# A change to a kernel

A Trainium2 kernel in raw Bass. Each change is traced through the code before it is run; then its result is given, and at the end why.

## The inputs

From the reference program:

~~~python
kernel_name = 'mk_perceiver_d2_seqx_r4_a836a7'
~~~

The reference program's inputs, by name, type and shape:

~~~text
x: float32 [4, 256, 256]
ctx_1024: float32 [4, 4096, 256]
mask_1x1xSxS2_fk1: float32 [1, 1, 256, 4096]
L0_xattn_wq: float32 [256, 256]
L0_xattn_bq: float32 [256]
L0_xattn_wk: float32 [256, 256]
L0_xattn_bk: float32 [256]
L0_xattn_wv: float32 [256, 256]
L0_xattn_bv: float32 [256]
L0_xattn_wo: float32 [256, 256]
L0_xattn_bo: float32 [256]
L0_attn_Wqk: float32 [256, 256]
L0_attn_Wv: float32 [256, 256]
L0_attn_Wo: float32 [256, 256]
L0_attn_tau: float32 [16, 1, 1]
L0_ffn_Wg: float32 [256, 8]
L0_ffn_W_in: float32 [8, 256, 1024]
L0_ffn_W_out: float32 [8, 512, 256]
L1_xattn_Wq: float32 [256, 512]
L1_xattn_Wk: float32 [256, 512]
L1_xattn_Wv: float32 [256, 512]
L1_xattn_Wo: float32 [512, 256]
L1_xattn_bo: float32 [256]
L1_attn_norm_w: float32 [256]
L1_attn_Wq: float32 [256, 256]
L1_attn_Wk: float32 [256, 128]
L1_attn_Wv: float32 [256, 128]
L1_attn_Wo: float32 [256, 256]
L1_attn_gate: float32 []
L1_attn_log_temperature: float32 []
L1_ffn_w1: float32 [1024, 256]
L1_ffn_b1: float32 [1024]
L1_ffn_w2: float32 [256, 1024]
L1_ffn_b2: float32 [256]
~~~

## The kernel

This version passes the check below. Parts that the changes do not touch are left out, as marked.

~~~python
from contextlib import ExitStack, contextmanager
import concourse.bass as bass
from concourse import mybir
F32 = mybir.dt.float32
BF16 = mybir.dt.bfloat16
U32 = mybir.dt.uint32
ALU = mybir.AluOpType
ACT = mybir.ActivationFunctionType
AX = mybir.AxisListType
P = 128
D = 256
KT = D // P
B = 4
S = 256
QT = S // P
N = B * S
NT = N // P
S2 = 4096
CH = 512
TPC = CH // P
PAIRS = S2 // CH // 2
UNITS = 16
NEG = -1.0e30
LOWEST = -3.0e38
# ... lines 25 to 30 left out
    def sem(self, name):
        self.held.append(self.stack.enter_context(self.nc.semaphore(name)))
        return self.held[-1]
# ... lines 34 to 39 left out
                def _(pool):
                    for held in self.held:
                        pool.sem_clear(held)
# ... lines 43 to 48 left out
        def _(pool):
            pool.memset(ident[:], 0.0).then_inc(cleared, 1)
            pool.memset(ones[:], 1.0).then_inc(cleared, 1)
            pool.wait_ge(cleared, 2)
            pool.affine_select(out=ident[:], in_=ident[:], compare_op=ALU.not_equal, fill=1.0, base=0,
                               pattern=[[-1, P]], channel_multiplier=1).then_inc(made, 1)
            pool.wait_ge(made, 1)
            pool.tensor_copy(identb[:], ident[:]).then_inc(made, 1)
        @block.sync
        def _(sp):
            sp.dma_start(x_rows.ap(), x_in.rearrange("b s d -> (b s) d")).then_inc(copied, 16)
            sp.wait_ge(copied, 16)
# ... lines 61 to 72 left out
        block = s.enter_context(nc.Block())
        @block.sync
        def _(sp):
            sp.dma_start(x[:], x_rows.ap().rearrange("(t p) d -> p t d", p=P)).then_inc(x_loaded, 16)
# ... lines 77 to 101 left out
        def _(pe):
            for t in range(NT):
                pe.wait_ge(normed, t + 1)
                for k in range(KT):
                    mm = pe.transpose(ps[t][:, k * P:(k + 1) * P], xn[:, t, k * P:(k + 1) * P], ident[:])
                mm.then_inc(turned, 1)
        @block.scalar
        def _(act):
            act.wait_ge(stats, 2 * NT + 1)
            act.activation(std[:], var[:], ACT.Sqrt).then_inc(root, 1)
            for t in range(NT):
                act.wait_ge(turned, t + 1)
                act.activation(xnT[:, :, t * P:(t + 1) * P],
                               ps[t][:, 0:D].rearrange("p (k n) -> p k n", k=KT), ACT.Copy).then_inc(kept, 1)
            act.wait_ge(kept, NT)
def split_queries(c, xnT, w_q, b_q, scale, HD, qs, tag, prefetch=None, q_max=None):
    nc = c.nc
    G = HD // P
    w_loaded, q_ready, q_cut, q_left, q_stored = (c.sem(tag + n) for n in
                                                  ("w_loaded", "q_ready", "q_cut", "q_left", "q_stored"))
    with ExitStack() as s:
        w = s.enter_context(nc.sbuf_tensor(tag + "w", [P, KT, HD], F32))
        bias = s.enter_context(nc.sbuf_tensor(tag + "bias", [P, G], F32))
        q = s.enter_context(nc.sbuf_tensor(tag + "q", [P, G, N], F32))
        rest = s.enter_context(nc.sbuf_tensor(tag + "rest", [P, G, N], F32))
        parts = s.enter_context(nc.sbuf_tensor(tag + "parts", [P, 3, G, N], BF16))
        ps = [s.enter_context(nc.psum_tensor(f"{tag}ps{i}", [P, 512], F32)) for i in range(8)]
        block = s.enter_context(nc.Block())
# ... lines 130 to 132 left out
        def _(sp):
            sp.dma_start(w[:], w_q.rearrange("(k p) n -> p k n", p=P)).then_inc(w_loaded, 16)
            if b_q is not None:
                sp.dma_start(bias[:], b_q.rearrange("(g p) -> p g", p=P),
                             allow_slow_non_contiguous=True).then_inc(w_loaded, 16)
            for i, part_of in enumerate((1, 3, 4)):
                sp.wait_ge(q_cut, part_of * G)
                sp.dma_start(qs.ap()[i].rearrange("(g p) n -> p g n", p=P), parts[:, i]).then_inc(q_stored, 16)
            sp.wait_ge(q_stored, 48)
        @block.tensor
        def _(pe):
            pe.wait_ge(w_loaded, loads)
            for g in range(G):
                for half in range(halves):
                    for k in range(KT):
                        mm = pe.matmul(ps[(g * halves + half) % 8][:], w[:, k, g * P:(g + 1) * P],
                                       xnT[:, k, half * 512:(half + 1) * 512], start=k == 0, stop=k == KT - 1)
                    mm.then_inc(q_ready, 1)
        @block.scalar
        def _(act):
            if prefetch is not None:
                prefetch(act)
            act.wait_ge(w_loaded, loads)
            for g in range(G):
                for half in range(halves):
                    act.wait_ge(q_ready, g * halves + half + 1)
                    act.activation(q[:, g, half * 512:(half + 1) * 512], ps[(g * halves + half) % 8][:],
                                   ACT.Identity, bias=bias[:, g:g + 1] if b_q is not None else 0.0).then_inc(q_left, 1)
# ... lines 161 to 179 left out
LAST = S2 - 2 * CH
def scale_mask(c, m, mask_in, lo, hi, short, bias_qk, bias_kq, ident, tag):
# ... lines 182 to 184 left out
    with ExitStack() as s:
        mT = s.enter_context(nc.sbuf_tensor(tag + "mT", [P, KEYS, S], F32))
        ps = [s.enter_context(nc.psum_tensor(f"{tag}ps{i}", [P, 512], F32)) for i in range(8)]
        block = s.enter_context(nc.Block())
# ... lines 189 to 196 left out
        def _(sp):
            def run():
                sp.wait_ge(scaled, QT)
                sp.dma_start(bias_qk.ap()[:, lo:hi].rearrange("(i p) k -> p i k", p=P), m[:, :, lo:hi]).then_inc(stored, 16)
                sp.wait_ge(kept, KEYS // 2)
                sp.dma_start(bias_kq.ap()[lo:hi].rearrange("(t p) q -> p t q", p=P), mT[:]).then_inc(stored, 16)
                sp.wait_ge(stored, 32)
            where_needed(sp, run)
        @block.vector
        def _(dve):
            def run():
                dve.wait_ge(mask_in, 16)
                for i in range(QT):
                    dve.tensor_scalar(m[:, i, lo:hi], m[:, i, lo:hi], -1.0e9, None, ALU.mult).then_inc(scaled, 1)
            where_needed(dve, run)
# ... lines 212 to 224 left out
        def _(act):
            def run():
                for t in range(0, KEYS, 2):
                    act.wait_ge(turned, t + 2)
                    act.activation(mT[:, t:t + 2, :], ps[t // 2 % 8][:].rearrange("p (t q) -> p t q", t=2),
                                   ACT.Copy).then_inc(kept, 1)
            where_needed(act, run)
def survey(c, m, mask_in, lead, lead_in, w_k, b_k, q_max, dh, short, ident, tag):
    nc = c.nc
    w_in, step, turned = c.sem(tag + "w_in"), c.sem(tag + "step"), c.sem(tag + "turned")
    with ExitStack() as s:
        def sb(n, shape, dt=F32):
            return s.enter_context(nc.sbuf_tensor(tag + n, shape, dt))
        wk, bk = sb("wk", [P, KT * D]), sb("bk", [1, D])
        low, part, pack, most, row, term = (sb("low", [P, 2 * QT]), sb("part", [P, B]), sb("pack", [P, 8]),
                                            sb("most", [8, 1]), sb("row", [1, 8]), sb("term", [1, 8]))
        ps = [s.enter_context(nc.psum_tensor(f"{tag}ps{i}", [P, 512], F32)) for i in range(2)]
        block = s.enter_context(nc.Block())
        @block.sync
        def _(sp):
            sp.dma_start(wk[:].rearrange("p (k n) -> p k n", k=KT), w_k.rearrange("(k p) n -> p k n", p=P)).then_inc(w_in, 16)
            sp.dma_start(bk[:], b_k.rearrange("(a n) -> a n", a=1)).then_inc(w_in, 16)
        @block.tensor
        def _(pe):
            pe.wait_ge(step, 4)
            pe.transpose(ps[0][0:8, 0:P], pack[:], ident[:]).then_inc(turned, 1)
            pe.wait_ge(step, 5)
            pe.transpose(ps[1][0:1, 0:8], most[:], ident[0:8, 0:8]).then_inc(turned, 1)
# ... lines 253 to 292 left out
def cross_attention(c, H, ctx, w_k, b_k, w_v, qs, k_rows, v_rows, o_rows, sum_rows, bias_qk, bias_kq, short,
# ... lines 294 to 297 left out
    dh = 16 if small else 64
    HD = H * dh
    G = HD // P
    VW = dh + 1 if small else dh
    HV = H * VW
    VU = G
    TPV = TPC // VU
    UM = H * QT
    SETS = H * TPC // 4
    HS = 4 if small else 2
    TS = 4 // HS
    SLOT_K, SLOT_Q = (0, 0, 1, 1, 0, 2), (0, 1, 0, 1, 2, 0)
    KQ = 6 * dh if small else P
    STEPS = "tkkvv" if small else "tkkvkvkvv"
    ACT_STEPS = "kksvsv" if small else "kksvskvskvsv"
    POOL_STEPS = "rrtt" if small else "rrttrtrt"
    NPARTS = 3 if small else 2
    ND = 6 if small else 4
    NDQ = 6 if small else 8
    NDO = 1 if small else 2
    ONE, M0, S0 = 16, 2 * UM, 2 * SETS
    def sem(n):
        return c.sem(tag + n)
    w_loaded, ones_set, ones_put = sem("w_loaded"), sem("ones_set"), sem("ones_put")
    ctx_in, q_in, max_in, o_out, k_out = sem("ctx_in"), sem("q_in"), sem("max_in"), sem("o_out"), sem("k_out")
    bias_in, v_out, v_in, biasT_in = ([sem(f"{n}{u}") for u in range(2)] for n in
                                      ("bias_in", "v_out", "v_in", "biasT_in"))
    keys_in = [[sem(f"keys_in{u}{half}") for half in range(2)] for u in range(2)]
    ctx_turned, ctxT_kept = sem("ctx_turned"), sem("ctxT_kept")
    k_made, k_kept, k_half, k_rest, k_cut2, k_cut3 = (sem(n) for n in
                                                      ("k_made", "k_kept", "k_half", "k_rest", "k_cut2", "k_cut3"))
    v_made, v_kept = sem("v_made"), sem("v_kept")
    scored, reduced, folded, best_reset = sem("scored"), sem("reduced"), sem("folded"), sem("best_reset")
    negated, max_turned, max_cut, acc_reset = sem("negated"), sem("max_turned"), sem("max_cut"), sem("acc_reset")
    out_reset, set_scored, biased, probs, used = (sem(n) for n in ("out_reset", "set_scored", "biased", "probs", "used"))
    summed, sums_made, o_kept = sem("summed"), sem("sums_made"), sem("o_kept")
    LOADS = 32 if b_k is None else 48
    def choose(eng, run):
        if short is None:
# ... lines 337 to 345 stand in the diff
        eng.sem_inc(settled[n], 1)
    with ExitStack() as s:
        def sb(n, shape, dt=F32):
            return s.enter_context(nc.sbuf_tensor(tag + n, shape, dt))
        keys = sb("keys", [P, PAIRS, 2 * UNITS, CH], BF16)
        query = sb("query", [P, H if small else 3 * H, S], BF16)
        ctx_sb = sb("ctx_sb", [P, TPC, D])
        ctxT = sb("ctxT", [P, KT, CH])
        work = sb("work", [P, 4096])
        value = [sb(f"value{u}", [P, TPC, HV]) for u in range(2)]
        v_stage = [sb(f"v_stage{u}", [P, TPV, H, VW]) for u in range(2)]
        wk, wv = sb("wk", [P, KT, HD]), sb("wv", [P, KT, HD])
        bk = sb("bk", [P, G])
        best, best_c, neg = sb("best", [P, UM]), sb("best_c", [P, UM]), sb("neg", [P, UM])
        neg_rest, neg_parts = sb("neg_rest", [UM, P]), sb("neg_parts", [UM, 3, P], BF16)
        if masked:
            bias = [sb(f"bias{u}", [P, QT, CH]) for u in range(2)]
            biasT = [sb(f"biasT{u}", [P, TPC, S]) for u in range(2)]
            junk = [sb(f"junk{u}", [P, CH], BF16) for u in range(2)]
# ... lines 365 to 367 left out
        kf = [work[:, g * CH:(g + 1) * CH] for g in range(2)]
        rest = [work[:, (2 + g) * CH:(3 + g) * CH] for g in range(2)]
        kparts = work[:, 2048:4096].bitcast(BF16)[:, 0:NPARTS * G * CH].rearrange("p (i g n) -> p i g n", i=NPARTS, g=G)
        out_sb = value[0][:].rearrange("p t c -> p (t c)")[:, 0:1024]
        sum_sb = None if small else value[0][:].rearrange("p t c -> p (t c)")[:, 1024:2048]
        slot = [work[:, i * 1024:(i + 1) * 1024] for i in range(4)]
        bank = [s.enter_context(nc.psum_tensor(f"{tag}bank{i}", [P, 512], F32)) for i in range(4)]
        duo = [s.enter_context(nc.psum_tensor(f"{tag}duo{i}", [P, 1024], F32)) for i in range(2)]
        quad = [duo[i // 2][:, i % 2 * 512:i % 2 * 512 + 512] for i in range(4)]
        block = s.enter_context(nc.Block())
        @block.sync
        def _(sp):
            sp.dma_start(wk[:], w_k.rearrange("(k p) n -> p k n", p=P)).then_inc(w_loaded, 16)
# ... lines 381 to 389 left out
            def run(lo):
# ... lines 391 to 399 left out
                with sp.Fori(0, B) as b:
# ... lines 401 to 422 left out
                    def store_chunk(p, u):
# ... lines 424 to 429 left out
                        def store_keys(half):
# ... lines 431 to 442 left out
                            else:
                                for part in range(2):
                                    for odd in range(2):
                                        to, at = dh * (1 - odd), u * UNITS + half * 8 + 2 * odd + part
                                        sp.dma_start(keys[to:to + dh, bass.ds(p, 1), at:u * UNITS + half * 8 + 8:4, :]
                                                     .rearrange("d p h n -> d (p h) n"),
                                                     kparts[dh * odd:dh * odd + dh, part, gs]).then_inc(keys_in[u][half], 16)
# ... lines 450 to 465 left out
                    sp.wait_ge(max_cut, b * 4 + 4)
                    for i in range(3):
                        row = query[KQ + i:KQ + i + 1] if small else shift[i:i + 1]
                        sp.dma_start(row.rearrange("o h (i q) -> o (h i) q", i=QT), neg_parts[:, i, :]).then_inc(max_in, 16)
                    for i in range(2):
                        sp.wait_ge(v_out[i], b * (CHUNKS * VU * 8) + (CHUNKS * VU * 8 + ONE))
                    sp.wait_ge(o_out, b * (NDO * 16) + ONE)
                    settle(sp, "sp")
                    with sp.Fori(lo, PAIRS) as p:
                        n = b * CHUNKS + (p - lo) * 2
                        for u in range(2):
                            sp.wait_ge(used, n * SETS + (u * SETS - SETS + S0))
                            rows = bass.ds(b * S2 + p * 2 * CH + u * CH, CH)
                            sp.dma_start(value[u][:], v_rows.ap()[rows, :].rearrange("(t k) c -> k t c", k=P)).then_inc(v_in[u], 16)
                            if masked:
                                sp.dma_start(biasT[u][:], bias_kq.ap()[bass.ds(p * 2 * CH + u * CH, CH), :]
                                             .rearrange("(t k) q -> k t q", k=P)).then_inc(biasT_in[u], 16)
                    sp.wait_ge(o_kept, b + 1 + ONE)
                    sp.dma_start(o_rows.ap()[bass.ds(b, 1)].rearrange("b p n -> (b p) n"), out_sb).then_inc(o_out, 16)
                    if not small:
                        sp.dma_start(sum_rows.ap()[bass.ds(b, 1)].rearrange("b p n -> (b p) n"), sum_sb).then_inc(o_out, 16)
            choose(sp, run)
            sp.wait_ge(o_out, B * NDO * 16 + ONE)
        @block.gpsimd
        def _(pool):
            if small:
                pool.memset(work[96:128, 0:2048].bitcast(BF16), 1.0).then_inc(ones_set, 1)
                for u in range(2):
                    pool.wait_ge(ones_set, u + 1)
                    pool.memset(v_stage[u][:], 1.0).then_inc(ones_set, 1)
            else:
                pool.memset(onesb[:], 1.0).then_inc(ones_set, 1)
                pool.wait_ge(ones_set, 1)
                pool.memset(shift[:], 0.0).then_inc(ones_set, 1)
            pool.sem_inc(k_rest, ONE)
            def run(lo):
                PAIRS_RUN = PAIRS - lo
                CHUNKS = 2 * PAIRS_RUN
                with pool.Fori(0, B) as b:
                    pool.wait_ge(ctx_turned, b * CHUNKS + ONE)
                    pool.dma_start(ctx_sb[:], ctx[bass.ds(b, 1), lo * 2 * CH:lo * 2 * CH + CH, :]
                                   .rearrange("b (t k) c -> k (b t) c", k=P)).then_inc(first_in, 16)
                    if not small:
                        pool.wait_ge(o_kept, b + ONE)
# ... lines 510 to 513 left out
                    with pool.Fori(lo, PAIRS) as p:
                        for u in range(2):
                            m = (b * CHUNKS + (p - lo) * 2) * G + u * G
                            def finished(before):
                                step, g = before
                                if not small and step == "r":
                                    pool.wait_ge(k_rest, m + (g + 1 + ONE))
                                elif not small:
                                    pool.wait_ge(k_cut3, m + (g + 1))
                            def first_rest(g):
                                pool.wait_ge(k_kept, m + (g + 1 + ONE))
# ... lines 525 to 734 left out
                    def make_keys(p, u, g):
                        n = counted(p)
                        pe.wait_ge(ctxT_kept, n + (u + 1))
                        pe.wait_ge(k_kept, n * G + (u * G + g - 1 + ONE))
                        for k in range(KT):
                            mm = pe.matmul(bank[2 + g % 2][:], wk[:, k, g * P:(g + 1) * P], ctxT[:, k, :],
                                           start=k == 0, stop=k == KT - 1)
                        mm.then_inc(k_made, 1)
# ... lines 743 to 851 left out
def project_heads(c, H, o_rows, sum_rows, b_v, w_o, b_o, x_rows, ones, tag):
# ... lines 853 to 859 left out
    with ExitStack() as s:
        def sb(n, shape, dt=F32):
            return s.enter_context(nc.sbuf_tensor(tag + n, shape, dt))
# ... lines 863 to 873 left out
        ps = [s.enter_context(nc.psum_tensor(f"{tag}ps{i}", [P, 512], F32)) for i in range(8)]
        block = s.enter_context(nc.Block())
# ... lines 876 to 907 left out
        def _(pe):
# ... lines 909 to 915 left out
            for t in range(NT):
                pe.wait_ge(normed, 2 * (t // QT) + 2)
                if small and t == 0:
                    pe.wait_ge(inverted, 2 * B)
                for g in range(4):
                    at = g * S + t % QT * P
# ... lines 922 to 924 left out
        def _(dve):
# ... lines 926 to 932 left out
            for i in range(2 * B):
                cols = slice(i % 2 * 512, i % 2 * 512 + 512)
                dve.wait_ge(inverted, i + 1)
                if small:
                    dve.tensor_tensor(inv[:, i // 2, cols], inv[:, i // 2, cols], o[:, i // 2, cols],
                                      ALU.mult).then_inc(inverted, 1)
                    dve.wait_ge(inverted, 2 * B + i + 1)
                    for g in range(i % 2 * 2, i % 2 * 2 + 2):
                        ins = dve.tensor_scalar(on[:, i // 2, g * S:(g + 1) * S], inv[:, i // 2, g * S:(g + 1) * S],
                                                bv[:, g:g + 1], None, ALU.add)
                    ins.then_inc(normed, 1)
                else:
                    dve.tensor_tensor(on[:, i // 2, cols], inv[:, i // 2, cols], o[:, i // 2, cols],
                                      ALU.mult).then_inc(normed, 1)
            dve.wait_ge(x_in, 16)
# ... lines 948 to 953 stand in the diff
    w_in, picks, tau_col = c.sem(tag + "w_in"), c.sem(tag + "picks"), c.sem(tag + "tau_col")
    qk_made, qk_kept, v_made, v_kept = (c.sem(tag + n) for n in ("qk_made", "qk_kept", "v_made", "v_kept"))
    gram_made, step, norms, exped, mixed, mix_kept = (c.sem(tag + n) for n in
                                                     ("gram_made", "step", "norms", "exped", "mixed", "mix_kept"))
    x_in, projected, added, stored = (c.sem(tag + n) for n in ("x_in", "projected", "added", "stored"))
    GB = B * KT
    with ExitStack() as s:
        def sb(n, shape, dt=F32):
            return s.enter_context(nc.sbuf_tensor(tag + n, shape, dt))
        wqk, wv, wo = sb("wqk", [P, KT, D]), sb("wv", [P, KT, D]), sb("wo", [P, KT, D])
        tau_sb = sb("tau_sb", [16, 1])
        pick = sb("pick", [16, D])
        tau_c = sb("tau_c", [P, KT])
        same = sb("same", [P, P])
        off = sb("off", [P, P])
# ... lines 969 to 976 left out
        ps = [s.enter_context(nc.psum_tensor(f"{tag}ps{i}", [P, 512], F32)) for i in range(8)]
        block = s.enter_context(nc.Block())
        @block.sync
        def _(sp):
            for w, src in ((wqk, w_qk), (wv, w_v), (wo, w_o)):
                sp.dma_start(w[:], src.rearrange("(k p) n -> p k n", p=P)).then_inc(w_in, 16)
            sp.dma_start(tau_sb[:], tau.rearrange("h a b -> h (a b)")).then_inc(w_in, 16)
            sp.dma_start(x[:], x_rows.ap().rearrange("(t p) d -> p t d", p=P)).then_inc(x_in, 16)
            sp.wait_ge(added, NT)
            sp.dma_start(x_rows.ap().rearrange("(t p) d -> p t d", p=P), x[:]).then_inc(stored, 16)
            sp.wait_ge(stored, 16)
        @block.gpsimd
        def _(pool):
            pool.memset(pick[:], 1.0).then_inc(picks, 1)
            pool.wait_ge(picks, 1)
            pool.affine_select(out=pick[:], in_=pick[:], compare_op=ALU.is_ge, fill=0.0, base=0,
                               pattern=[[1, D]], channel_multiplier=-DH).then_inc(picks, 1)
            pool.wait_ge(picks, 2)
            pool.affine_select(out=pick[:], in_=pick[:], compare_op=ALU.is_ge, fill=0.0, base=DH - 1,
                               pattern=[[-1, D]], channel_multiplier=DH).then_inc(picks, 1)
# ... lines 997 to 1109 left out
    w_in, built, logits, step, exped, counted = (c.sem(tag + n) for n in
                                                 ("w_in", "built", "logits", "step", "exped", "counted"))
    with ExitStack() as s:
        def sb(n, shape, dt=F32):
            return s.enter_context(nc.sbuf_tensor(tag + n, shape, dt))
# ... lines 1115 to 1125 left out
        g2, den, rden, part = sb("g2", [P, 2, NT]), sb("den", [P, NT]), sb("rden", [P, NT]), sb("part", [P, 2, NT, E])
        ps = [s.enter_context(nc.psum_tensor(f"{tag}ps{i}", [P, 512], F32)) for i in range(2)]
        block = s.enter_context(nc.Block())
        @block.sync
        def _(sp):
            sp.dma_start(wg[:], w_g.rearrange("(k p) n -> p k n", p=P)).then_inc(w_in, 16)
        @block.gpsimd
        def _(pool):
            pool.memset(upto[:], 1.0).then_inc(built, 1)
            pool.memset(onesb[:], 1.0).then_inc(built, 1)
            for e in range(E):
                pool.memset(iota[:, e:e + 1], float(e)).then_inc(built, 1)
            pool.wait_ge(built, 2 + E)
            pool.affine_select(out=upto[:], in_=upto[:], compare_op=ALU.is_ge, fill=0.0, base=0,
                               pattern=[[1, P]], channel_multiplier=-1).then_inc(built, 1)
# ... lines 1141 to 1156 left out
        def _(act):
            act.wait_ge(step, 3)
            act.activation(pr[:], lg[:], ACT.Exp).then_inc(exped, 1)
# ... lines 1160 to 1223 left out
    ONE = 16
    x_in, w_loaded, hidden, gelued, gated, out_made, added, stored = (
        c.sem(tag + n) for n in ("x_in", "w_loaded", "hidden", "gelued", "gated", "out_made", "added", "stored"))
    win_in, wout_in = ([c.sem(f"{tag}{n}{u}") for u in range(2)] for n in ("win_in", "wout_in"))
    with ExitStack() as s:
        def sb(n, shape, dt=F32):
            return s.enter_context(nc.sbuf_tensor(tag + n, shape, dt))
# ... lines 1231 to 1236 left out
        block = s.enter_context(nc.Block())
# ... lines 1238 to 1279 left out
        def _(act):
            with act.Fori(0, E // 2) as e:
                for i in range(2 * HIDS):
                    act.wait_ge(hidden, e * (2 * HIDS) + (i + 1))
                    act.wait_ge(gated, e * (2 * HIDS) + (i - 1 + ONE))
                    act.activation(ga[i % 2][:], ps[2 * (i % 2)][:], ACT.Gelu).then_inc(gelued, 1)
# ... lines 1286 to 1319 left out
    H, KV, DH = 4, 2, 64
    NQK = (H + KV) * DH
    w_in, x_in, step, rooted, spread, scaled = (c.sem(tag + n) for n in
                                               ("w_in", "x_in", "step", "rooted", "spread", "scaled"))
    masks, qkv_made, qkv_kept, turned, kept = (c.sem(tag + n) for n in ("masks", "qkv_made", "qkv_kept", "turned", "kept"))
    scored, masked, maxed, exped, p_turned, p_kept = (c.sem(tag + n) for n in
                                                     ("scored", "masked", "maxed", "exped", "p_turned", "p_kept"))
    mixed, o_normed, o_turned, o_kept, projected, blended, added, stored = (
        c.sem(tag + n) for n in ("mixed", "o_normed", "o_turned", "o_kept", "projected", "blended", "added", "stored"))
    with ExitStack() as s:
        def sb(n, shape, dt=F32):
            return s.enter_context(nc.sbuf_tensor(tag + n, shape, dt))
# ... lines 1332 to 1343 left out
        top, bias, total, inv = (sb(n, [P, NT, H]) for n in ("top", "bias", "total", "inv"))
# ... lines 1345 to 1348 left out
        duo = [s.enter_context(nc.psum_tensor(f"{tag}duo{i}", [P, 1024], F32)) for i in range(3)]
        mixp = s.enter_context(nc.psum_tensor(tag + "mixp", [P, 512], F32))
        outp = s.enter_context(nc.psum_tensor(tag + "outp", [P, 512], F32))
        block = s.enter_context(nc.Block())
# ... lines 1353 to 1370 left out
        def _(pool):
            pool.memset(cmask[:], 0.0).then_inc(masks, 1)
            pool.wait_ge(masks, 1)
            for i in range(QT):
                pool.affine_select(out=cmask[:, i, :], in_=cmask[:, i, :], compare_op=ALU.is_ge, fill=NEG, base=i * P,
                                   pattern=[[-1, S]], channel_multiplier=1).then_inc(masks, 1)
# ... lines 1377 to 1542 left out
    w_in, x_in, wstep, summed, step, rooted = (c.sem(tag + n) for n in ("w_in", "x_in", "wstep", "summed", "step", "rooted"))
# ... lines 1544 to 1546 left out
    h_turned, h_kept, down_made, added, stored, hstep, biased = (
        c.sem(tag + n) for n in ("h_turned", "h_kept", "down_made", "added", "stored", "hstep", "biased"))
    with ExitStack() as s:
        def sb(n, shape, dt=F32):
            return s.enter_context(nc.sbuf_tensor(tag + n, shape, dt))
# ... lines 1552 to 1561 left out
        junk = [sb(f"junk{i}", [P, F]) for i in range(2)]
# ... lines 1563 to 1570 left out
        block = s.enter_context(nc.Block())
# ... lines 1572 to 1752 left out
def perceiver(nc, a, out, stages=range(1, 7)):
    with ExitStack() as stack:
# ... lines 1755 to 1757 left out
        o_rows = nc.dram_tensor("o_rows", [B, P, 1024], F32, kind="Internal")
        sum_rows = nc.dram_tensor("sum_rows", [B, P, 1024], F32, kind="Internal")
        q0 = nc.dram_tensor("q0", [3, 256, N], BF16, kind="Internal")
        q1 = nc.dram_tensor("q1", [3, 512, N], BF16, kind="Internal")
        k0 = nc.dram_tensor("k0", [2, 3, 256, CH], BF16, kind="Internal")
        v0 = nc.dram_tensor("v0", [B * S2, 16 * 17], F32, kind="Internal")
        v1 = nc.dram_tensor("v1", [B * S2, 8 * 64], F32, kind="Internal")
        bias_qk = nc.dram_tensor("bias_qk", [S, S2], F32, kind="Internal")
        bias_kq = nc.dram_tensor("bias_kq", [S2, S], F32, kind="Internal")
        ident = stack.enter_context(nc.sbuf_tensor("ident", [P, P], F32))
# ... lines 1768 to 1771 left out
        def normed(s, tag):
            xn = s.enter_context(nc.sbuf_tensor(tag + "xn", [P, NT, D], F32))
            xnT = s.enter_context(nc.sbuf_tensor(tag + "xnT", [P, KT, N], F32))
            layer_norm(c, x_rows, xn, xnT, ident, tag)
            return xn, xnT
        if 1 in stages:
            with c.stage():
                short = stack.enter_context(nc.sbuf_tensor("short", [1, 1], mybir.dt.int32))
                with ExitStack() as s:
                    mask_in, lead_in = c.sem("mask_in"), [c.sem(f"lead_in{b}") for b in range(B)]
                    m = s.enter_context(nc.sbuf_tensor("m", [P, QT, S2], F32))
                    lead = [s.enter_context(nc.sbuf_tensor(f"lead{b}", [P, LAST // P * D], F32)) for b in range(B)]
                    q_max = s.enter_context(nc.sbuf_tensor("q_max", [P, 1], F32))
                    def prefetch(act):
                        act.dma_start(m[:], a["mask_1x1xSxS2_fk1"][0, 0].rearrange("(i p) k -> p i k", p=P)).then_inc(mask_in, 16)
                        for b in range(B):
                            act.dma_start(lead[b][:], a["ctx_1024"][b, 0:LAST].rearrange("(p t) c -> p (t c)", p=P)
                                          ).then_inc(lead_in[b], 16)
                    with ExitStack() as t:
                        _, xnT = normed(t, "n0_")
                        split_queries(c, xnT, a["L0_xattn_wq"], a["L0_xattn_bq"], 0.25, 256, q0, "q0_", prefetch, q_max[:])
# ... lines 1793 to 1798 stand in the diff
        if 2 in stages:
            with c.stage(), ExitStack() as s:
                _, xnT = normed(s, "n1_")
                channel_attention(c, xnT, a["L0_attn_Wqk"], a["L0_attn_Wv"], a["L0_attn_Wo"], a["L0_attn_tau"], x_rows,
                                  ident, ones, "ch_")
        if 3 in stages:
            with c.stage(), ExitStack() as s:
                _, xnT = normed(s, "n2_")
                gate = s.enter_context(nc.sbuf_tensor("gate", [P, NT, 8], F32))
                onesb = s.enter_context(nc.sbuf_tensor("onesb", [P, P], BF16))
                route(c, xnT, a["L0_ffn_Wg"], gate, ones, onesb, "r_")
                experts(c, xnT, gate, a["L0_ffn_W_in"], a["L0_ffn_W_out"], x_rows, "e_")
        if 4 in stages:
            with c.stage():
                with ExitStack() as s:
                    _, xnT = normed(s, "n3_")
                    split_queries(c, xnT, a["L1_xattn_Wq"], None, 0.125, 512, q1, "q1_")
                cross_attention(c, 8, a["ctx_1024"], a["L1_xattn_Wk"], None, a["L1_xattn_Wv"], q1, None, v1, o_rows,
# ... lines 1817 to 1849 left out
~~~

## The check

Each version is built for the chip and then run in the instruction-level simulator with its race detector on. The run must end, and the outputs must be finite and agree with the reference within bounds. A version can fail by a data race, a semaphore race, a deadlock, NaN or inf, wrong values, a read of memory that it has not written, or a refusal by the build. The simulator fills memory that was never written with NaN and refuses most reads of bytes that still belong to an earlier tile. The race detector takes semaphore waits and drains, with what follows from them, as order. Queue order serves between TensorE's matmuls and transposes, except in the row-tile case below; on another engine it does not order a compute instruction's write after an earlier compute instruction's read, whatever the distance. It also counts as data races, when nothing orders them, two engines on one PSUM bank and 32-partition quadrant, reads included; two matmuls from different row tiles of one tiling mode into one bank and quadrant; and two Pool instructions in which different Q7 cores both read or both write the same 16 partitions, the cores being counted from each operand's start partition. A wait on an engine's compute instruction covers its earlier compute instructions. Most reads of SBUF or PSUM bytes last written under another tensor's name are refused, padding included.

## Change 1, to the kernel above

~~~diff
--- before.py
+++ after.py
@@ -337,9 +337,7 @@
             run(0)
         else:
             last_only = eng.value_load(short[0:1, 0:1], min_val=0, max_val=1)
-            with eng.If(last_only == 1):
-                run(PAIRS - 1)
-            with eng.Else():
+            with eng.If(last_only == 0):
                 run(0)
     settled = {n: sem("settled_" + n) for n in ("sp", "dve", "pe", "pool")}
     def settle(eng, n):
@@ -948,6 +946,342 @@
             for t in range(NT):
                 dve.wait_ge(projected, t + 1)
                 dve.tensor_tensor(x[:, t, :], ps[t][:, 0:D], x[:, t, :], ALU.add).then_inc(added, 1)
+def short_attention(c, ctx, w_k, b_k, w_v, qs, k_rows, v_rows, o_rows, bias_qk, bias_kq, short, ident, tag):
+    nc = c.nc
+    H, dh = 16, 16
+    HD = H * dh
+    G = HD // P
+    VW = dh + 1
+    HV = H * VW
+    VU = 2
+    TPV = TPC // VU
+    UM = H * QT
+    SETS = H * TPC // 4
+    SLOT_K, SLOT_Q = (0, 0, 1, 1, 0, 2), (0, 1, 0, 1, 2, 0)
+    KQ = 6 * dh
+    ND = 6
+    STEPS, ACT_STEPS = "tkkvv", "kksvsv"
+    EARLY, GAP = 3, 2
+    ONE, M0, S0 = 16, 2 * UM, 2 * SETS
+    def sem(n):
+        return c.sem(tag + n)
+    w_loaded, ones_set, ones_put, bias_in = sem("w_loaded"), sem("ones_set"), sem("ones_put"), sem("bias_in")
+    ctx_in, q_in, max_in, o_out, biasT_in = (sem(n) for n in ("ctx_in", "q_in", "max_in", "o_out", "biasT_in"))
+    v_out, v_in = ([sem(f"{n}{u}") for u in range(2)] for n in ("v_out", "v_in"))
+    keys_in = [[sem(f"keys_in{u}{half}") for half in range(2)] for u in range(2)]
+    ctx_turned, ctxT_kept, k_out = sem("ctx_turned"), sem("ctxT_kept"), sem("k_out")
+    k_made, k_kept, k_rest, k_cut2, k_cut3 = (sem(n) for n in ("k_made", "k_kept", "k_rest", "k_cut2", "k_cut3"))
+    v_made, v_kept, scored, reduced, folded = (sem(n) for n in ("v_made", "v_kept", "scored", "reduced", "folded"))
+    max_turned, max_cut, out_reset, set_scored = (sem(n) for n in ("max_turned", "max_cut", "out_reset", "set_scored"))
+    biased, probs, used, o_kept = (sem(n) for n in ("biased", "probs", "used", "o_kept"))
+    settled = {n: sem("settled_" + n) for n in ("sp", "dve")}
+    def settle(eng, n):
+        eng.sem_inc(settled[n], 1)
+    def where_short(eng, run):
+        last_only = eng.value_load(short[0:1, 0:1], min_val=0, max_val=1)
+        with eng.If(last_only == 1):
+            run()
+    with ExitStack() as s:
+        def sb(n, shape, dt=F32):
+            return s.enter_context(nc.sbuf_tensor(tag + n, shape, dt))
+        keys = sb("keys", [P, B, 2 * UNITS, CH], BF16)
+        query = sb("query", [P, B, H, S], BF16)
+        room = sb("room", [P, 2 * TPC * HV])
+        ctx_sb = room[:, 0:TPC * D].rearrange("p (t c) -> p t c", t=TPC)
+        ctxT = room[:, TPC * D:2 * TPC * D].rearrange("p (k n) -> p k n", k=KT)
+        value = [room[:, u * TPC * HV:(u + 1) * TPC * HV].rearrange("p (t c) -> p t c", t=TPC) for u in range(2)]
+        work = sb("work", [P, 4096])
+        kf = [work[:, g * CH:(g + 1) * CH] for g in range(2)]
+        rest = [work[:, (2 + g) * CH:(3 + g) * CH] for g in range(2)]
+        kparts = work[:, 2048:4096].bitcast(BF16)[:, 0:3 * G * CH].rearrange("p (i g n) -> p i g n", i=3, g=G)
+        slot = [work[:, i * 1024:(i + 1) * 1024] for i in range(4)]
+        stage = sb("stage", [P, 2 * TPV * HV])
+        v_stage = [stage[:, u * TPV * HV:(u + 1) * TPV * HV].rearrange("p (t h w) -> p t h w", t=TPV, h=H) for u in range(2)]
+        out_sb = stage[:, 0:1024]
+        bias_sb = sb("bias_sb", [P, 2, 2 * CH])
+        bias = [bias_sb[:, u, :].rearrange("p (i k) -> p i k", i=QT) for u in range(2)]
+        biasT = [bias_sb[:, u, :].rearrange("p (t q) -> p t q", t=TPC) for u in range(2)]
+        wk, wv, bk = sb("wk", [P, KT, HD]), sb("wv", [P, KT, HD]), sb("bk", [P, G])
+        junk = [sb(f"junk{u}", [P, CH], BF16) for u in range(2)]
+        best = sb("best", [P, 2, UM])
+        neg = sb("neg", [P, B, UM])
+        neg_rest, neg_parts = sb("neg_rest", [P, P]), sb("neg_parts", [P, 3, P], BF16)
+        bank = [s.enter_context(nc.psum_tensor(f"{tag}bank{i}", [P, 512], F32)) for i in range(4)]
+        duo = [s.enter_context(nc.psum_tensor(f"{tag}duo{i}", [P, 1024], F32)) for i in range(2)]
+        quad = [duo[i // 2][:, i % 2 * 512:i % 2 * 512 + 512] for i in range(4)]
+        block = s.enter_context(nc.Block())
+        @block.sync
+        def _(sp):
+            def store_chunk(b, u):
+                n = b * 2 + u
+                def store_keys(half):
+                    sp.wait_ge(k_cut2, n * G + half + 1)
+                    sp.wait_ge(k_cut3, n * G + half + 1)
+                    rows = k_rows.ap()[u, :, half * P:(half + 1) * P, :]
+                    sp.dma_start(rows.rearrange("i k n -> k i n"), kparts[:, :, half]).then_inc(k_out, 16)
+                    sp.wait_ge(k_out, n * 32 + (half * 16 + 16))
+                    at = u * UNITS + half * 8
+                    for i, part in enumerate(SLOT_K):
+                        sp.dma_start(keys[i * dh:(i + 1) * dh, bass.ds(b, 1), at:at + 8, :].rearrange("d b h n -> d (b h) n"),
+                                     rows[part].rearrange("(h d) n -> d h n", d=dh)).then_inc(keys_in[u][half], 16)
+                store_keys(0)
+                store_keys(1)
+                for v in range(VU):
+                    sp.wait_ge(v_kept, n * VU + (v + 1 + ONE))
+                    rows = bass.ds(b * S2 + (LAST + u * CH + v * TPV * P), TPV * P)
+                    sp.dma_start(v_rows.ap()[rows, :].rearrange("(t k) c -> k t c", k=P),
+                                 v_stage[v % 2].rearrange("p t h w -> p t (h w)")).then_inc(v_out[v % 2], 16)
+            def run():
+                for half in range(2):
+                    sp.sem_inc(keys_in[1][half], ONE)
+                for v in range(2):
+                    sp.sem_inc(v_out[v], ONE)
+                sp.dma_start(ctx_sb, ctx[0, LAST:LAST + CH].rearrange("(t k) c -> k t c", k=P)).then_inc(ctx_in, 16)
+                sp.dma_start(wk[:], w_k.rearrange("(k p) n -> p k n", p=P)).then_inc(w_loaded, 16)
+                sp.dma_start(wv[:], w_v.rearrange("(k p) n -> p k n", p=P)).then_inc(w_loaded, 16)
+                sp.dma_start(bk[:], b_k.rearrange("(g p) -> p g", p=P), allow_slow_non_contiguous=True).then_inc(w_loaded, 16)
+                for u in range(2):
+                    sp.dma_start(bias[u], bias_qk.ap()[:, LAST + u * CH:LAST + (u + 1) * CH]
+                                 .rearrange("(i q) k -> q i k", q=P)).then_inc(bias_in, 16)
+                for b in range(B):
+                    for i, part in enumerate(SLOT_Q):
+                        sp.dma_start(query[i * dh:(i + 1) * dh, b, :, :],
+                                     qs.ap()[part, :, b * S:(b + 1) * S].rearrange("(h d) q -> d h q", d=dh)).then_inc(q_in, 16)
+                store_chunk(0, 0)
+                store_chunk(0, 1)
+                sp.wait_ge(ones_set, 3)
+                for b in range(B):
+                    for at in range(0, 2 * UNITS, 8):
+                        if b or at:
+                            sp.dma_start(keys[KQ:KQ + 3, b, at:at + 8, :], keys[KQ:KQ + 3, 0, 0:8, :]).then_inc(ones_put, 16)
+                with sp.Fori(1, B) as b:
+                    for u in range(2):
+                        store_chunk(b, u)
+                sp.wait_ge(max_cut, 4)
+                for i in range(3):
+                    sp.dma_start(query[KQ + i:KQ + i + 1].rearrange("o b h (i q) -> o (b h i) q", i=QT),
+                                 neg_parts[:, i, :]).then_inc(max_in, 16)
+                for u in range(2):
+                    sp.dma_start(biasT[u], bias_kq.ap()[LAST + u * CH:LAST + (u + 1) * CH, :]
+                                 .rearrange("(t k) q -> k t q", k=P)).then_inc(biasT_in, 16)
+                for v in range(2):
+                    sp.wait_ge(v_out[v], 2 * B * 16 + ONE)
+                with sp.Fori(0, B) as b:
+                    for u in range(2):
+                        sp.wait_ge(used, b * (2 * SETS) + (u * SETS - SETS + S0))
+                        rows = bass.ds(b * S2 + (LAST + u * CH), CH)
+                        sp.dma_start(value[u], v_rows.ap()[rows, :].rearrange("(t k) c -> k t c", k=P)).then_inc(v_in[u], 16)
+                    sp.wait_ge(o_kept, b + 1 + ONE)
+                    sp.dma_start(o_rows.ap()[bass.ds(b, 1)].rearrange("b p n -> (b p) n"), out_sb).then_inc(o_out, 16)
+                sp.wait_ge(o_out, B * 16 + ONE)
+            where_short(sp, run)
+        @block.gpsimd
+        def _(pool):
+            def run():
+                for u in range(2):
+                    pool.memset(v_stage[u], 1.0).then_inc(ones_set, 1)
+                    pool.wait_ge(ones_set, u + 1)
+                pool.memset(keys[KQ:P, 0, 0:8, :], 1.0).then_inc(ones_set, 1)
+                pool.wait_ge(ones_set, 3)
+                with pool.Fori(0, B) as b:
+                    for u in range(2):
+                        m = b * (2 * G) + u * G
+                        for g in range(G):
+                            pool.wait_ge(k_kept, m + (g + 1 + ONE))
+                            pool.tensor_tensor(rest[g], kf[g], kparts[:, 0, g], ALU.subtract).then_inc(k_rest, 1)
+                        for g in range(G):
+                            pool.wait_ge(k_cut2, m + (g + 1))
+                            pool.tensor_tensor(kparts[:, 2, g], rest[g], kparts[:, 1, g], ALU.subtract).then_inc(k_cut3, 1)
+            where_short(pool, run)
+        @block.scalar
+        def _(act):
+            def make_chunk(b, u, following):
+                n = b * 2 + u
+                act.wait_ge(ctx_turned, n + 1)
+                if following is not None:
+                    fb, fu = following
+                    act.dma_start(ctx_sb, ctx[bass.ds(fb, 1), LAST + fu * CH:LAST + (fu + 1) * CH, :]
+                                  .rearrange("b (t k) c -> k (b t) c", k=P)).then_inc(ctx_in, 16)
+                for k in range(KT):
+                    ins = act.activation(ctxT[:, k, :], bank[k][:], ACT.Copy)
+                ins.then_inc(ctxT_kept, 1)
+                for x, step in enumerate(ACT_STEPS):
+                    g = ACT_STEPS[:x].count(step)
+                    if step == "k":
+                        act.wait_ge(k_made, n * G + g + 1)
+                        act.wait_ge(k_rest, n * G + (g - 1 + ONE))
+                        act.wait_ge(keys_in[1 - u][g], b * (ND * 16) + (ND * 16 if u == 1 else ONE))
+                        act.activation(kf[g], bank[2 + g][:], ACT.Identity, bias=bk[:, g:g + 1])
+                        act.activation(kparts[:, 0, g], bank[2 + g][:], ACT.Identity, bias=bk[:, g:g + 1]).then_inc(k_kept, 1)
+                    elif step == "s":
+                        act.wait_ge(k_rest, n * G + (g + 1 + ONE))
+                        act.activation(kparts[:, 1, g], rest[g], ACT.Copy).then_inc(k_cut2, 1)
+                    else:
+                        act.wait_ge(v_made, n * VU + g + 1)
+                        act.wait_ge(v_out[g], n * 16 + ONE)
+                        act.activation(v_stage[g][:, :, :, 0:dh], bank[g][:].rearrange("p (t h w) -> p t h w", t=TPV, h=H),
+                                       ACT.Copy).then_inc(v_kept, 1)
+            def run():
+                act.sem_inc(k_kept, ONE)
+                act.sem_inc(v_kept, ONE)
+                act.sem_inc(k_rest, ONE)
+                act.sem_inc(o_out, ONE)
+                act.sem_inc(o_kept, ONE)
+                act.wait_ge(w_loaded, 48)
+                act.wait_ge(ones_set, 2)
+                with act.Fori(0, B - 1) as b:
+                    make_chunk(b, 0, (b, 1))
+                    make_chunk(b, 1, (b + 1, 0))
+                make_chunk(B - 1, 0, (B - 1, 1))
+                make_chunk(B - 1, 1, None)
+                with act.Fori(0, B) as b:
+                    for i in range(2 * SETS):
+                        act.wait_ge(biased, b * (2 * SETS) + (i + 1 + S0))
+                        act.activation(slot[i % 4], slot[i % 4], ACT.Exp).then_inc(probs, 1)
+                    act.wait_ge(used, b * (2 * SETS) + (2 * SETS + S0))
+                    act.wait_ge(o_out, b * 16 + ONE)
+                    act.activation(out_sb[:, 0:512], bank[0][:], ACT.Copy)
+                    act.activation(out_sb[:, 512:1024], bank[1][:], ACT.Copy).then_inc(o_kept, 1)
+            where_short(act, run)
+        @block.vector
+        def _(dve):
+            def run():
+                dve.sem_inc(reduced, M0)
+                dve.sem_inc(biased, S0)
+                dve.wait_ge(bias_in, 32)
+                with dve.Fori(0, B) as b:
+                    for u in range(2):
+                        n = b * (2 * UM) + u * UM
+                        for i in range(UM):
+                            dve.wait_ge(scored, n + (i + 1))
+                            dve.wait_ge(reduced, n + (i - 1 + M0))
+                            settle(dve, "dve")
+                            dve.tensor_tensor_reduce(junk[i % 2][:], quad[i % 4], bias[u][:, i % QT, :], 1.0, LOWEST,
+                                                     ALU.add, ALU.max, best[:, u, i:i + 1]).then_inc(reduced, 1)
+                    dve.wait_ge(reduced, b * (2 * UM) + (2 * UM + M0))
+                    mine = neg[:, bass.ds(b, 1), :].rearrange("p b i -> p (b i)")
+                    dve.tensor_tensor(mine, best[:, 0, :], best[:, 1, :], ALU.max).then_inc(folded, 1)
+                    dve.wait_ge(folded, b + 1)
+                dve.tensor_scalar(neg[:], neg[:], -1.0, None, ALU.mult).then_inc(folded, 1)
+                dve.wait_ge(max_turned, 1)
+                dve.tensor_copy(neg_parts[:, 0, :], quad[0][:, 0:P]).then_inc(max_cut, 1)
+                dve.wait_ge(max_cut, 1)
+                dve.tensor_tensor(neg_rest[:], quad[0][:, 0:P], neg_parts[:, 0, :], ALU.subtract).then_inc(max_cut, 1)
+                dve.wait_ge(max_cut, 2)
+                dve.tensor_copy(neg_parts[:, 1, :], neg_rest[:]).then_inc(max_cut, 1)
+                dve.wait_ge(max_cut, 3)
+                dve.tensor_tensor(neg_parts[:, 2, :], neg_rest[:], neg_parts[:, 1, :], ALU.subtract).then_inc(max_cut, 1)
+                dve.wait_ge(biasT_in, 32)
+                dve.wait_ge(v_kept, 2 * B * VU + ONE)
+                with dve.Fori(0, B) as b:
+                    for i in range(2 * SETS):
+                        u, at = i // SETS, i % SETS
+                        dve.wait_ge(set_scored, b * (2 * SETS) + (i + 1))
+                        dve.wait_ge(used, b * (2 * SETS) + (i - 3 + S0))
+                        dve.tensor_tensor(slot[i % 4].rearrange("p (h q) -> p h q", h=4),
+                                          duo[i % 2][:].rearrange("p (h q) -> p h q", h=4),
+                                          biasT[u][:, at // 4:at // 4 + 1, :].broadcast_to([P, 4, S]),
+                                          ALU.add).then_inc(biased, 1)
+                        if i == 1:
+                            dve.wait_ge(o_kept, b + ONE)
+                            settle(dve, "dve")
+                            dve.memset(bank[0][:], 0.0)
+                            dve.memset(bank[1][:], 0.0).then_inc(out_reset, 1)
+            where_short(dve, run)
+        @block.tensor
+        def _(pe):
+            def turn(b, u):
+                n = b * 2 + u
+                pe.wait_ge(ctx_in, n * 16 + 16)
+                pe.wait_ge(v_kept, n * VU + ONE)
+                for k in range(KT):
+                    for t in range(TPC):
+                        mm = pe.transpose(bank[k][:, t * P:(t + 1) * P], ctx_sb[:, t, k * P:(k + 1) * P], ident[:])
+                mm.then_inc(ctx_turned, 1)
+            def make_keys(b, u, g):
+                n = b * 2 + u
+                pe.wait_ge(ctxT_kept, n + 1)
+                pe.wait_ge(k_kept, n * G + (g - 1 + ONE))
+                for k in range(KT):
+                    mm = pe.matmul(bank[2 + g][:], wk[:, k, g * P:(g + 1) * P], ctxT[:, k, :], start=k == 0, stop=k == KT - 1)
+                mm.then_inc(k_made, 1)
+            def make_values(b, u, v):
+                for t in range(TPV):
+                    for k in range(KT):
+                        at = (v * TPV + t) * P
+                        mm = pe.matmul(bank[v][:, t * HD:(t + 1) * HD], ctxT[:, k, at:at + P], wv[:, k, :],
+                                       start=k == 0, stop=k == KT - 1)
+                mm.then_inc(v_made, 1)
+            def make(b, u, first, last):
+                for x in range(first, min(last, len(STEPS))):
+                    if STEPS[x] == "t":
+                        turn(b, u)
+                    elif STEPS[x] == "k":
+                        make_keys(b, u, STEPS[:x].count("k"))
+                    else:
+                        make_values(b, u, STEPS[:x].count("v"))
+            def score_chunk(b, u, after, later):
+                n = b * 2 + u
+                for i in range(UM):
+                    h, q = i // QT, slice(i % QT * P, i % QT * P + P)
+                    if i % (UM // 2) == 0:
+                        pe.wait_ge(keys_in[u][i // (UM // 2)], b * (ND * 16) + (ND * 16 + ONE * u))
+                    pe.wait_ge(reduced, n * UM + (i - 3 + M0))
+                    pe.matmul(quad[i % 4], query[0:KQ, bass.ds(b, 1), h, q].rearrange("k b q -> k (b q)"),
+                              keys[0:KQ, bass.ds(b, 1), u * UNITS + h, :].rearrange("k b n -> k (b n)"),
+                              start=True, stop=True).then_inc(scored, 1)
+                    if after is not None and i % GAP == 0 and i < 10 * GAP:
+                        x = EARLY + i // GAP
+                        make(*after, x, x + 1)
+                    if later is not None and i >= 10 * GAP and i % (2 * GAP) == 0:
+                        x = i // (2 * GAP) - 5
+                        make(*later, x, x + 1)
+            def score_set(b, i):
+                u, t, first = i // SETS, i % SETS // 4, i % 4 * 4
+                pe.wait_ge(biased, b * (2 * SETS) + (i - 1 + S0))
+                for x in range(4):
+                    mm = pe.matmul(duo[i % 2][:, x * S:(x + 1) * S],
+                                   keys[0:KQ + 3, bass.ds(b, 1), u * UNITS + first + x, t * P:(t + 1) * P]
+                                   .rearrange("k b n -> k (b n)"),
+                                   query[0:KQ + 3, bass.ds(b, 1), first + x, :].rearrange("k b q -> k (b q)"),
+                                   start=True, stop=True)
+                mm.then_inc(set_scored, 1)
+            def use_set(b, i):
+                u, t, group = i // SETS, i % SETS // 4, i % 4
+                if i % SETS == 0:
+                    pe.wait_ge(v_in[u], b * 16 + 16)
+                if i == 0:
+                    pe.wait_ge(out_reset, b + 1)
+                pe.wait_ge(probs, b * (2 * SETS) + (i + 1))
+                for x in range(4):
+                    h = group * 4 + x
+                    mm = pe.matmul(bank[group // 2][x * 32:x * 32 + VW, group % 2 * S:group % 2 * S + S],
+                                   value[u][:, t, h * VW:(h + 1) * VW], slot[i % 4][:, x * S:(x + 1) * S],
+                                   start=False, stop=True, skip_group_check=True)
+                mm.then_inc(used, 1)
+            def run():
+                pe.sem_inc(used, S0)
+                pe.wait_ge(w_loaded, 48)
+                make(0, 0, 0, len(STEPS))
+                make(0, 1, 0, EARLY)
+                pe.wait_ge(q_in, B * ND * 16)
+                with pe.Fori(0, B - 1) as b:
+                    score_chunk(b, 0, (b, 1), (b + 1, 0))
+                    score_chunk(b, 1, (b + 1, 0), (b + 1, 1))
+                score_chunk(B - 1, 0, (B - 1, 1), None)
+                score_chunk(B - 1, 1, None, None)
+                pe.wait_ge(folded, B + 1)
+                pe.transpose(quad[0][:, 0:P], neg[:].rearrange("p b i -> p (b i)"), ident[:]).then_inc(max_turned, 1)
+                pe.wait_ge(ones_put, (B * 4 - 1) * 16)
+                pe.wait_ge(max_in, 48)
+                with pe.Fori(0, B) as b:
+                    for i in range(2 * SETS):
+                        score_set(b, i)
+                        if i >= 2:
+                            use_set(b, i - 2)
+                    use_set(b, 2 * SETS - 2)
+                    use_set(b, 2 * SETS - 1)
+            where_short(pe, run)
 def channel_attention(c, xnT, w_qk, w_v, w_o, tau, x_rows, ident, ones, tag):
     nc = c.nc
     DH = 16
@@ -1793,6 +2127,8 @@
                     scale_mask(c, m, mask_in, LAST, S2, None, bias_qk, bias_kq, ident, "m1_")
                     survey(c, m, mask_in, lead, lead_in, a["L0_xattn_wk"], a["L0_xattn_bk"], q_max[:], 16, short, ident, "sv_")
                     scale_mask(c, m, mask_in, 0, LAST, short, bias_qk, bias_kq, ident, "m0_")
+                short_attention(c, a["ctx_1024"], a["L0_xattn_wk"], a["L0_xattn_bk"], a["L0_xattn_wv"], q0, k0, v0, o_rows,
+                                bias_qk, bias_kq, short, ident, "b0_")
                 cross_attention(c, 16, a["ctx_1024"], a["L0_xattn_wk"], a["L0_xattn_bk"], a["L0_xattn_wv"], q0, k0, v0, o_rows,
                                 None, bias_qk, bias_kq, short, first_in[0], ident, ones, "a0_")
                 project_heads(c, 16, o_rows, None, a["L0_xattn_bv"], a["L0_xattn_wo"], a["L0_xattn_bo"], x_rows, ones, "p0_")
~~~

### Trace

1. Hunks, in order.
 - `choose` in `cross_attention`: the branch `last_only == 1` with `run(PAIRS - 1)` goes, and `run(0)` now sits under `eng.If(last_only == 0)`. Every engine that calls `choose` is touched.
 - New `short_attention`: about 40 semaphores, SBUF `keys` to `neg_parts`, eight PSUM banks (`bank` 4, `duo` 2x2), with work on all engines under `where_short`.
 - A call with tag `b0_` before the `a0_` call. Both write `o_rows` and share `k0` and `v0`.

2. Space of `short_attention`, in bytes per partition: keys 4*32*512*2 = 131072, query 32768, room 8704, work 16384, stage 4352, bias_sb 8192, wk+wv 4096, bk 8, junk 2048, best 256, neg 512, neg_rest 512, neg_parts 768. The sum is 209672. The Trainium skill's SBUF page gives about 208 KiB usable, so about 3200 remain. `ident` takes 512 and `short` 4; the declarations at 1768-1771 are left out, but two more [P,P] tensors (F32 and BF16) would need 768. It appears to fit. PSUM is exactly 8 banks.

3. Views. `ctx_sb` is room 0:1024, `ctxT` 1024:2048 and `value` 0:1088 and 1088:2176. Do value loads overwrite `ctxT` early? SP first waits `v_out[v]` for 2*B*16+ONE = 144 = 8 chunks*16+16. Each of those DMAs follows `v_kept`, hence `v_made`, hence the matmuls that read `ctxT`. Closed.

4. Key chain, chunks n = 0, 1, 2. ACT writes `kf[g]` and `kparts[:,0,g]` after `k_rest >= n*2+g-1+16` and `keys_in[1-u][g]`. For n=1 the latter is `keys_in[0][g] >= 96`, six DMAs; for n=2 it is `keys_in[1][g] >= 96+16 = 112`, six plus the preset. Those DMAs follow `k_out`, which follows `k_cut2` and `k_cut3`. Pool's rewrite of `rest[g]` after its own earlier read is therefore ordered through SP and ACT, and `k_rows[u]` is reread before it is rewritten. At b=3 the thresholds are 384 (u=1) and 304 (u=0), the exact totals. No partial count can meet one.

5. PE order. `make(0,0)` does all five steps and `make(0,1,0,3)` does "tkk". `score_chunk(0,0)` makes values of (0,1) at i=0 and i=2 (x=3, 4; larger x is empty), and of (1,0) makes t, k, k at i=20, 24, 28 (x=0, 1, 2). ACT's `v` for (0,1) needs `v_made`, which needs `keys_in[0][0] >= 96` to start scoring. SP reaches that inside `store_chunk(0,0)`. `turn` for n=2 needs `v_kept >= 20`, given by chunk 1. The last call, `score_chunk(B-1,1,None,None)`, makes nothing further. No cycle.

6. Reduction. `quad[i%4]` is rewritten after `reduced >= n*32+i-3+64`, when i-4 is read. `junk[i%2]` waits for i-2. `best` is folded and `folded >= b+1` is awaited before the next b. `neg` [P, 4*32] is transposed after `folded >= 5`, and `quad[0]` is not overwritten until `max_in >= 48`, which follows `max_cut >= 4`. `biasT` lands on `bias` only after `max_cut >= 4`, past all reads.

7. Unwritten rows? Pool writes ones into `keys[96:128, 0, 0:8]`. Fifteen DMAs carry rows 96 to 98 to the other slots, and PE waits `ones_put >= 240`. Query rows 96 to 98 come from `max_in`. The Pool memset starting at partition 96 uses other cores than the `v_stage` memsets, but `pool.wait_ge(ones_set, u + 1)` stands between. Closed.

8. Sets, i=0, 1, 2, middle, 31. `duo[i%2]` waits `biased` for i-2, and `slot[i%4]` waits `used` for i-4. DVE's first write to `work` follows `biasT_in >= 32`; SP issued that after the last `k_cut3` and `k_out`. At i=1 DVE zeroes banks 0 and 1 after `o_kept >= b+16`; PE's `use_set(b,0)` comes after `score_set(b,2)`, which needs only `biased` for i=0. By the skill's PSUM page, a zero seed with no `first_mm` is right whether the bits are set or clear. Outputs start at partitions 0, 32, 64, 96 with M=17, and the remaining rows come from the memset.

9. Output. `out_sb` shares `stage` with the `v_stage` DMAs; `used` depends on `v_in`, issued after all `v_out`. The head layout (partition 32*x, column 256*group) suits `at = g * S + ...` in `project_heads`. SP waits `o_out >= 80`: preset 16 plus four DMAs of 16, both inside `run`. `short_attention` ends on the short branch and is skipped whole otherwise.

10. Now the removed branch and the waits that went with it. In `cross_attention` SP ends with `choose(sp, run)` and then, outside `run`, `sp.wait_ge(o_out, B * NDO * 16 + ONE)`. For H=16, NDO is 1, so the threshold is 4*16+16 = 80. The only DMA increments of `o_out` printed are the stores inside `run`, `sp.dma_start(o_rows...).then_inc(o_out, 16)`. Do the `b0_` stores count? No: `sem(n)` returns `c.sem(tag + n)`, so `b0_o_out` is another semaphore than `a0_o_out`.

11. Case `short` = 0: `short_attention` does nothing, `run(0)` executes and `o_out` reaches 80. Case `short` = 1: every `choose` in `a0_` skips `run`. Before the change `run(PAIRS - 1)` gave the four stores; now none is issued. At most the preset of ONE arrives (its line is left out), giving 16 against 80. SP waits for ever and its block cannot end. `project_heads` is never reached.

12. Which case does the check take? `setup_inputs` and the lines of `survey` that set `short` are left out. The whole added path serves `short` = 1, and the mask is prefetched to decide it, which makes that case the likely one. Other unconditional waits in the `a0_` block are partly hidden, but the SP wait alone suffices.

13. Weighing. Inside `short_attention` the riskiest accesses (`value` over `ctxT`, `slot` over `kparts`, `biasT` over `bias`) close by the `v_out`, `biasT_in` and `max_cut` waits. The outstanding fault is the SP wait for `a0_o_out` at 80, certain to hang whenever `short` is 1 and harmless when it is 0. The forecast is a hang in the `a0_` block after `short_attention` has completed.

Verdict before the run: it deadlocks (chance of passing: 12 in 100).

### Result

The version deadlocked.

~~~text
DeadlockException: Deadlock detected!
simulate(): machine quiescent with 5 timeline(s) still parked — deadlock:
  The program has branches, so an instruction said to be still to come may never run.
  Core 0: SP is stuck at I-8530 (UnconditionalBranch): a0_o_out (Sem178) is 16 and must be >= 80. SP I-4995 (DMACopy, kernel.py:482) would have added 16, but SP has gone past it and it hasn't run.
  Core 0: PE is stuck at I-8542 (EventSemaphore, just before kernel.py:911): barrier_Pool_Activation_PE_DVE_SP_release (Sem97) is 0 and must be >= 1. PL I-8549 (EventSemaphore, just before kernel.py:898) would add 4, but comes 1 instruction after I-8548, where PL is stuck; 20 more instructions would add to it.
  Core 0: ACT is stuck at I-8540 (EventSemaphore): barrier_Pool_Activation_PE_DVE_SP_release (Sem97) is 0 and must be >= 1. PL I-8549 (EventSemaphore, just before kernel.py:898) would add 4, but comes 1 instruction after I-8548, where PL is stuck; 20 more instructions would add to it.
  Core 0: PL is stuck at I-8548 (EventSemaphore, just before kernel.py:898): barrier_Pool_Activation_PE_DVE_SP_gather (Sem96) is 3 and must be >= 4. SP I-8545 (Drain, just before kernel.py:877) would add 1, but comes 1 instruction after I-8530, where SP is stuck; 80 more instructions would add to it.
  Core 0: DVE is stuck at I-8544 (EventSemaphore, just before kernel.py:930): barrier_Pool_Activation_PE_DVE_SP_release (Sem97) is 0 and must be >= 1. PL I-8549 (EventSemaphore, just before kernel.py:898) would add 4, but comes 1 instruction after I-8548, where PL is stuck; 20 more instructions would add to it.
~~~

## Trying a fix

Steps 10 and 11 found this fault. The message's a0_o_out at 16 is the preset, and 80 is 4*16+16. SP I-4995 is the store in the skipped `run`; the other four engines, with barrier gather at 3 of 4, only await SP.

~~~diff
--- before.py
+++ after.py
@@ -483,6 +483,6 @@
                     if not small:
                         sp.dma_start(sum_rows.ap()[bass.ds(b, 1)].rearrange("b p n -> (b p) n"), sum_sb).then_inc(o_out, 16)
+                sp.wait_ge(o_out, B * NDO * 16 + ONE)
             choose(sp, run)
-            sp.wait_ge(o_out, B * NDO * 16 + ONE)
         @block.gpsimd
         def _(pool):
~~~

The wait now stands in `run`, after the loop whose stores it counts, so a skipped `run` leaves nothing to await, and the other paths keep the same wait. The four other engines already reached the closing barrier. The main risk is a left-out one: the weight loads are issued outside `run`, and if the `w_loaded` wait lies inside it, those loads may race with later tensors or the semaphore clear. Chance of passing: 72 in 100.

The patched version passed the check.

The pass confirms that SP's wait was the fault that stopped the block, and the patch cures it: the wait now goes with the stores it counts, on either value of `short`. It adds no order and gives up nothing of the change. The forecast's worry over `w_loaded` rested on left-out lines, and no race was reported. Whether the check also ran `short` = 0 is not shown, and the patched version was not run on a chip.

## Why change 1 failed

The rule comes from the code and the message: a wait needs its increments on the path taken. Before the change both branches of `choose` called `run`, and its loop over `B` stored `o_rows` four times whatever `lo` was, so a wait after the branch was always met. A chip (not run) would hang as well; the Trainium skill's hang page names unsatisfiable semaphore waits as a cause.

The trace in hindsight. The forecast of a hang was right, by the right cause. Steps 10 and 11 decided it. The result agrees with the preset that step 11 inferred, and it settles step 12's doubt whether the check takes `short` = 1; that step rested on left-out lines.

Recounted: the SBUF sum 209672, thresholds 144, 384 and 304, and `ones_put` 240 all hold. So does step 4's 112: n=2 has u=0 and b=1, which gives 1*96 + 16.

The patched version keeps `short_attention` unchanged, which supports the closures of steps 3 to 9 in the simulator only.

To carry over. When a change removes a branch that raised semaphores, by transfers or by other instructions, look for waits that count those increments and still run without the branch, on any engine, and compute the semaphore's value on the path that now skips them.
